# A change to a kernel

A Trainium2 kernel in Tile. Each change is traced through the code before it is run; then its result is given, and at the end why.

## The inputs

The reference program's inputs, by name, type and shape:

~~~text
x: float32 [16, 64, 256]
ctx_1024: float32 [16, 1601, 256]
L0_xattn_Wq: float32 [256, 256]
L0_xattn_bq: float32 [256]
L0_xattn_Wk: float32 [256, 256]
L0_xattn_bk: float32 [256]
L0_xattn_Wv: float32 [256, 256]
L0_xattn_bv: float32 [256]
L0_xattn_Wo: float32 [256, 256]
L0_xattn_bo: float32 [256]
L0_attn_weight_q: float32 [256, 256]
L0_attn_weight_k: float32 [256, 256]
L0_attn_weight_v: float32 [256, 256]
L0_attn_theta: float32 [256]
L0_ffn_in_proj_w: float32 [768, 256]
L0_ffn_in_proj_b: float32 [768]
L0_ffn_out_proj_w: float32 [256, 256]
L0_ffn_out_proj_b: float32 [256]
L0_ffn_ln1_g: float32 [256]
L0_ffn_ln1_b: float32 [256]
L0_ffn_ln2_g: float32 [256]
L0_ffn_ln2_b: float32 [256]
L0_ffn_wg: float32 [256, 8]
L0_ffn_w1: float32 [8, 256, 1024]
L0_ffn_b1: float32 [8, 1024]
L0_ffn_w2: float32 [8, 1024, 256]
L0_ffn_b2: float32 [8, 256]
L1_xattn_norm_w: float32 [256]
L1_xattn_norm_b: float32 [256]
L1_xattn_norm1_w: float32 [256]
L1_xattn_norm1_b: float32 [256]
L1_xattn_Wq: float32 [256, 256]
L1_xattn_bq: float32 [256]
L1_xattn_Wk: float32 [256, 256]
L1_xattn_bk: float32 [256]
L1_xattn_Wv: float32 [256, 256]
L1_xattn_bv: float32 [256]
L1_xattn_Wo: float32 [256, 256]
L1_xattn_bo: float32 [256]
L1_attn_input_weights: float32 [256, 256]
L1_attn_xis: float32 [256]
L1_attn_proj_matrix: float32 [256, 256]
L1_ffn_q_node_w: float32 [15, 256]
L1_ffn_q_node_b: float32 [15]
L1_ffn_q_w1: float32 [16, 256, 64]
L1_ffn_q_b1: float32 [16, 64]
L1_ffn_q_w2: float32 [16, 64, 256]
L1_ffn_q_b2: float32 [16, 256]
L1_ffn_k_node_w: float32 [15, 256]
L1_ffn_k_node_b: float32 [15]
L1_ffn_k_w1: float32 [16, 256, 64]
L1_ffn_k_b1: float32 [16, 64]
L1_ffn_k_w2: float32 [16, 64, 256]
L1_ffn_k_b2: float32 [16, 256]
L1_ffn_v_node_w: float32 [15, 256]
L1_ffn_v_node_b: float32 [15]
L1_ffn_v_w1: float32 [16, 256, 64]
L1_ffn_v_b1: float32 [16, 64]
L1_ffn_v_w2: float32 [16, 64, 256]
L1_ffn_v_b2: float32 [16, 256]
~~~

## The kernel

This version passes the check below. Parts that the changes do not touch are left out, as marked.

~~~python
import math
from contextlib import ExitStack
import concourse.bass as bass
import concourse.tile as tile
from concourse import mybir
from concourse._compat import with_exitstack
from concourse.masks import make_identity
F32 = mybir.dt.float32
I32 = mybir.dt.int32
AF = mybir.ActivationFunctionType
ALU = mybir.AluOpType
AX = mybir.AxisListType
PSUM = bass.MemoryType.PSUM
P = 128
D = 256
B = 16
NQ = 64
NT = B * NQ
NB = NT // P
S = 1601
NC = 13
TAIL = S - 12 * P
SCH = [(0, 512), (512, 512), (1024, 512), (1536, S - 1536)]
PARTS = [(0, 4, 4 * P), (4, 3, 3 * P), (7, 3, 3 * P), (10, 3, S - 10 * P)]
NPART = len(PARTS)
KEY_STEPS = ((1, 0), (3, 0), (3, 1), (1, 1), (2, 0), (2, 1), (0, 0), (0, 1))
TURN_STEPS = ((3, 0), (3, 1), (1, 0), (1, 1), (2, 0), (2, 1), (0, 0), (0, 1))
VALUE_STEPS = (2, 1, 1, 2, 2, 2, 2, 1)
NEG = -3.0e38
MASKED = -1.0e30
EPS = 1e-5
GAMMA = 0.96875
TOP_K = 32
NE = 8
CAP = NT // NE
FF = 1024
COLS = {}
# ... lines 38 to 47 left out
NCOLS = _at
ROWS = ("L0_xattn_bo", "mha_bv", "mha_bo", "ln1_g", "ln1_b", "ln2_g", "ln2_b",
        "L1_bq", "L1_bv", "L1_bo", "xis")
NODES = 15
NROWS = len(ROWS) * D + 3 * NODES
# ... lines 53 to 74 left out
):
    nc = tc.nc
    const = ctx.enter_context(tc.tile_pool(name="const", bufs=1))
    small = ctx.enter_context(tc.tile_pool(name="small", bufs=3))
    def load_square(pool, src, n, name):
        t = pool.tile([P, n, 2, D], F32, name=name, tag=name)
        nc.gpsimd.dma_start(
            out=t.rearrange("p n c o -> p (n c) o"),
            in_=src.rearrange("(m p) o -> p m o", p=P),
        )
        return t
    X = const.tile([P, NB, D], F32, name="X")
    for k0 in (0, 4):
# ... lines 88 to 91 left out
    cols = const.tile([P, NCOLS], F32, name="cols")
    rows = const.tile([P, NROWS], F32, name="rows")
    def col(name, i):
        at, n = COLS[name]
        assert i < n
        return cols[:, at + i : at + i + 1]
    def row(name):
        at = ROWS.index(name) * D
        return rows[:, at : at + D]
    ident = const.tile([P, P], F32, name="ident")
    make_identity(nc, ident)
    ones = const.tile([P, P], F32, name="ones")
    nc.gpsimd.memset(ones, 1.0)
    eps = const.tile([P, 1], F32, name="eps")
    nc.gpsimd.memset(eps, EPS)
    eps2 = const.tile([P, 1], F32, name="eps2")
    nc.gpsimd.memset(eps2, EPS * EPS)
    nc.scalar.activation(small.tile([P, 1], F32, name="root"), eps, AF.Sqrt)
    turn = [0]
    def evacuate(dst, src):
        turn[0] += 1
        if turn[0] % 2:
            nc.scalar.copy(dst, src)
        else:
            nc.vector.tensor_copy(dst, src)
    def moments(src, k0, n, scale=1.0, bias=eps):
        st = small.tile([P, NB, 6], F32, name="ln_st", tag="ln_st")
        mv = small.tile([P, NB, 2], F32, name="ln_mv", tag="ln_mv")
        for k in range(n):
            nc.vector.bn_stats(out=st[:, k, :], in_=src[:, k0 + k, :])
            nc.vector.bn_aggr(out=mv[:, k, :], in_=st[:, k, :])
        rstd = small.tile([P, NB], F32, name="ln_rstd", tag="ln_rstd")
        nc.scalar.activation(rstd[:, 0:n], mv[:, 0:n, 1], AF.Sqrt, bias=bias, scale=scale)
        nc.vector.reciprocal(rstd[:, 0:n], rstd[:, 0:n])
        return mv, rstd
    HALVES = ((0, 4), (4, 4))
    def layernorm(dst, src, scale=1.0, bias=eps, halves=HALVES):
        for k0, n in halves:
            mv, rstd = moments(src, k0, n, scale, bias)
            for k in range(n):
                nc.vector.tensor_scalar(
                    dst[:, k0 + k, :], src[:, k0 + k, :], mv[:, k, 0:1], rstd[:, k : k + 1],
                    ALU.subtract, ALU.mult,
                )
    def transposed(src, pool, write, halves=(0, 1)):
        for half in halves:
            for c in range(2):
                ps = pool.tile([P, 512], F32, name="ps_t", tag="mm")
                for j in range(4):
                    nc.tensor.transpose(
                        ps[:, j * P : (j + 1) * P],
                        src[:, half * 4 + j, c * P : (c + 1) * P],
                        ident,
                    )
                write(c, half, ps)
    def to_cols(dst):
        def write(c, half, ps):
            evacuate(dst[:, c, half * 512 : (half + 1) * 512], ps)
        return write
    def project_T(pool, w, src, write, halves=(0, 1)):
        for half in halves:
            for oc in range(2):
                ps = pool.tile([P, 512], F32, name="ps_p", tag="mm")
                for dc in range(2):
                    nc.tensor.matmul(
                        ps,
                        lhsT=w[:, dc, oc * P : (oc + 1) * P],
                        rhs=src[:, dc, half * 512 : (half + 1) * 512],
                        start=(dc == 0),
                        stop=(dc == 1),
                    )
                write(oc, half, ps)
    def project(pool, w, src, write):
        for k in range(NB):
            ps = pool.tile([P, D], F32, name="ps_n", tag="mm")
            for dc in range(2):
                nc.tensor.matmul(
                    ps,
                    lhsT=src[:, dc, k * P : (k + 1) * P],
                    rhs=w[:, dc, :],
                    start=(dc == 0),
                    stop=(dc == 1),
                )
            write(k, ps)
    def biased(dst, name):
        def write(oc, half, ps):
            nc.scalar.activation(
                dst[:, oc, half * 512 : (half + 1) * 512], ps, AF.Identity, bias=col(name, oc)
            )
        return write
    def load_mem(pool, b):
        t = pool.tile([P, NC, D], F32, name="memt", tag="memt")
        nc.sync.dma_start(
            out=t[:, 0:12, :], in_=mem[b, 0 : 12 * P, :].rearrange("(c p) d -> p c d", p=P)
        )
        nc.sync.dma_start(out=t[0:TAIL, 12, :], in_=mem[b, 12 * P : S, :])
        return t
    def chunk(c):
        return P if c < 12 else TAIL
    with ExitStack() as ph:
        wp = ph.enter_context(tc.tile_pool(name="x0_w", bufs=1))
        act = ph.enter_context(tc.tile_pool(name="x0_act", bufs=1))
        memp = ph.enter_context(tc.tile_pool(name="x0_mem", bufs=6))
        work = ph.enter_context(tc.tile_pool(name="x0_work", bufs=2))
        ps_s = ph.enter_context(tc.tile_pool(name="x0_ps_s", bufs=1, space=PSUM))
        ps_m = ph.enter_context(tc.tile_pool(name="x0_ps_m", bufs=3, space=PSUM))
        ps_u = ph.enter_context(tc.tile_pool(name="x0_ps_u", bufs=1, space=PSUM))
# ... lines 199 to 201 left out
        def turned_pair(k, mems, memTs):
            for h in range(2):
                mems.append(load_mem(memp, 2 * k + h))
                memTs.append(work.tile([P, 2, S], F32, name="mT", tag="mT"))
            for n0, n in SCH:
                for h in range(2):
                    for dc in range(2):
                        pt = ps_m.tile([P, 512], F32, name="pt", tag="mm")
# ... lines 210 to 218 left out
        xnT = act.tile([P, 2, NT], F32, name="xnT", tag="b")
        qT = act.tile([P, 2, NT], F32, name="qT", tag="c")
        qbk = act.tile([P, NB], F32, name="qbk", tag="qbk")
        qkTs = []
        latest = [None]
        def queries(half):
            xn = act.tile([P, NB // 2, D], F32, name="xn", tag=f"a{half}")
# ... lines 226 to 232 left out
            for c in range(2):
                pt = ps_m.tile([P, 512], F32, name="ps_t", tag="mm")
# ... lines 235 to 240 left out
            qkT = act.tile([P, 2, NT // 2], F32, name="qkT", tag=f"a{half}")
            qkTs.append(qkT)
            project_T(ps_m, wk, qT, lambda oc, _, ps: evacuate(qkT[:, oc, :], ps), (half,))
            ps = ps_m.tile([P, NB // 2], F32, name="ps_b", tag="mm")
# ... lines 245 to 257 left out
        for _ in turned_pair(0, first_mems, first_memTs):
            pass
        nc.sync.dma_start(out=rows, in_=rows_in.partition_broadcast(P))
        UT = act.tile([P, 2, NT], F32, name="UT", tag="b")
        def scored_pair(k, memTs, sco):
            sc = ps_s.tile([P, 2048], F32, name="sc", tag="sc")
# ... lines 264 to 279 left out
        def choose(sco):
            left = work.tile([P, S], F32, name="left", tag="left", bufs=1)
            pr = work.tile([P, S], F32, name="pr", tag="pr")
            top = small.tile([P, TOP_K], F32, name="top", tag="top")
            nmax = small.tile([P, 1], F32, name="nmax", tag="nmax")
# ... lines 285 to 292 left out
            e32 = small.tile([P, TOP_K], F32, name="e32", tag="e32")
            tot = small.tile([P, 1], F32, name="tot", tag="tot")
            nc.scalar.activation(e32, top, AF.Exp, bias=nmax, accum_out=tot)
            rtot = small.tile([P, 1], F32, name="rtot", tag="rtot")
# ... lines 297 to 301 left out
        def gather(k, mems, pr, rtot):
            aT = work.tile([P, NC, P], F32, name="aT", tag="aT", bufs=1)
            for c0 in range(0, NC, 4):
                pt = ps_m.tile([P, 512], F32, name="pt", tag="mm")
# ... lines 306 to 318 left out
            pu = ps_u.tile([P, D], F32, name="pu", tag="pu")
# ... lines 320 to 330 left out
            un = work.tile([P, D], F32, name="un", tag="un")
            nc.vector.tensor_scalar(un, pu, rtot, None, ALU.mult)
            pt = ps_m.tile([P, D], F32, name="pt2", tag="mm")
# ... lines 334 to 342 left out
        for k in range(NB + 2):
            last = gather(k - 2, *chosen.pop(k - 2)) if k >= 2 else iter(())
            if k < NB:
# ... lines 346 to 350 left out
                sco = work.tile([P, S], F32, name="sco", tag="sco", bufs=1)
# ... lines 352 to 361 left out
        cT = act.tile([P, 2, NT], F32, name="cT", tag="c")
        project_T(ps_m, wvT, UT, biased(cT, "L0_xattn_bv"))
        def add0(k, ps):
            nc.vector.tensor_tensor(X[:, k, :], X[:, k, :], row("L0_xattn_bo"), ALU.add)
            nc.vector.tensor_tensor(X[:, k, :], X[:, k, :], ps, ALU.add)
# ... lines 367 to 369 left out
    wp = x1.enter_context(tc.tile_pool(name="x1_w", bufs=1))
    memp = x1.enter_context(tc.tile_pool(name="x1_mem", bufs=2))
    kvp = x1.enter_context(tc.tile_pool(name="x1_kv", bufs=2))
    early = ExitStack()
    ps_early = early.enter_context(tc.tile_pool(name="x1_ps_e", bufs=2, space=PSUM))
    w_x = load_square(wp, w_x1, 4, "w_x")
    wq, wk, wv, wo = (w_x[:, i, :, :] for i in range(4))
    def normalise(mt):
        st = small.tile([P, NC, 6], F32, name="m_st", tag="m_st")
        mv = small.tile([P, NC, 2], F32, name="m_mv", tag="m_mv")
        nc.gpsimd.memset(mv[:, 12, :], 1.0)
        for c in range(NC):
            m = chunk(c)
            nc.vector.bn_stats(out=st[0:m, c, :], in_=mt[0:m, c, :])
            nc.vector.bn_aggr(out=mv[0:m, c, :], in_=st[0:m, c, :])
            yield
        sd = small.tile([P, NC], F32, name="m_sd", tag="m_sd")
        nc.scalar.activation(sd, mv[:, :, 1], AF.Sqrt, bias=eps)
        rstd = small.tile([P, NC], F32, name="m_rstd", tag="m_rstd")
        nc.vector.reciprocal(rstd, sd)
        nmean = small.tile([P, NC], F32, name="m_nmean", tag="m_nmean")
        nc.gpsimd.tensor_scalar(nmean, mv[:, :, 0], -1.0, None, ALU.mult)
        for c in range(NC):
            m = chunk(c)
            nc.gpsimd.tensor_scalar(
                mt[0:m, c, :], mt[0:m, c, :], nmean[0:m, c : c + 1], rstd[0:m, c : c + 1],
                ALU.add, ALU.mult,
            )
            yield
    def turned_mem(mt, mT, pool):
        for part, dc in TURN_STEPS:
            c0, nch, n = PARTS[part]
            pt = pool.tile([P, 512], F32, name="pt", tag="mm")
# ... lines 403 to 414 left out
    def new_mT():
        return kvp.tile([P, 2, S], F32, name="mT", tag="mT")
    def keys(mT, kT, pool):
        for part, oc in KEY_STEPS:
            c0, _, n = PARTS[part]
            n0 = c0 * P
            ps = pool.tile([P, 512], F32, name="ps_k", tag="mm")
# ... lines 422 to 434 left out
    def values(mT, v, pool, copy):
        c0 = 0
        for n in VALUE_STEPS:
            m = chunk(c0)
            ps = pool.tile([P, 2, D], F32, name="ps_v", tag="mm")
# ... lines 440 to 453 left out
    def new_kv(b):
        pool = kvs_of[b % 2]
        return (
            pool.tile([P, 2, S], F32, name="kT", tag="kT"),
            pool.tile([P, NC, D], F32, name="v", tag="v"),
        )
    mems, mTs, kvs, kvs_of = {}, {}, {}, {}
    def fetch(b):
        mems[b] = load_mem(memp, b)
        return normalise(mems[b])
    def run(steps):
        for _ in steps:
            pass
    kvs_of[0] = x1.enter_context(tc.tile_pool(name="x1_kv0", bufs=1))
    with ExitStack() as ph:
        wp = ph.enter_context(tc.tile_pool(name="rt_w", bufs=1))
        act = ph.enter_context(tc.tile_pool(name="rt_act", bufs=1))
        ps_m = ph.enter_context(tc.tile_pool(name="rt_ps", bufs=6, space=PSUM))
        w = load_square(wp, w_ret, 3, "w_ret")
        diff = act.tile([P, P], F32, name="diff")
# ... lines 474 to 477 left out
        decay = act.tile([P, P], F32, name="decay")
        nc.scalar.activation(decay, diff, AF.Exp, scale=math.log(GAMMA))
# ... lines 480 to 484 left out
        pos = act.tile([P, NQ], F32, name="pos")
# ... lines 486 to 489 left out
        thetas = act.tile([P, 2, NQ], F32, name="thetas")
# ... lines 491 to 495 left out
        xn = act.tile([P, NB, D], F32, name="xn")
        layernorm(xn, X)
        xnT = act.tile([P, 2, NT], F32, name="xnT")
        transposed(xn, ps_m, to_cols(xnT))
        def turned(dst):
            def write(oc, half, ps):
                nc.vector.tensor_tensor(
                    dst[:, oc, half * 512 : (half + 1) * 512].rearrange("p (b t) -> p b t", t=NQ),
                    ps.rearrange("p (b t) -> p b t", t=NQ),
                    thetas[:, oc, :].unsqueeze(1).to_broadcast([P, 8, NQ]),
                    ALU.mult,
                )
            return write
        qT = act.tile([P, 2, NT], F32, name="qT")
        kT = act.tile([P, 2, NT], F32, name="kT")
        v = act.tile([P, NB, D], F32, name="v")
# ... lines 512 to 514 left out
        sT = act.tile([P, NB, P], F32, name="sT")
        for g in range(2):
            ps = ps_m.tile([P, 4, P], F32, name="ps_r", tag="mm")
# ... lines 518 to 531 left out
        for k in range(NB):
            ps = ps_m.tile([P, D], F32, name="ps_o", tag="mm")
            nc.tensor.matmul(ps, lhsT=sT[:, k, :], rhs=v[:, k, :], start=True, stop=True)
            nc.vector.tensor_tensor(X[:, k, :], X[:, k, :], ps, ALU.add)
    with ExitStack() as ph:
        wp = ph.enter_context(tc.tile_pool(name="ff_w", bufs=1))
        keep = ph.enter_context(tc.tile_pool(name="ff_keep", bufs=1))
        dram = ph.enter_context(
            tc.tile_pool(name="ff_dram", bufs=1, space=bass.MemoryType.DRAM)
        )
        ps_m = ph.enter_context(tc.tile_pool(name="ff_ps", bufs=2, space=PSUM))
        w = load_square(wp, w_mha, 4, "w_mha")
        wg = wp.tile([P, 2, NE], F32, name="wg")
        nc.gpsimd.dma_start(out=wg, in_=w_gate.rearrange("(c p) e -> p c e", p=P))
        disp = dram.tile([2 * NT, D], F32, name="disp")
        done = dram.tile([NT, D], F32, name="done")
        zero = wp.tile([P, D], F32, name="zero")
        nc.gpsimd.memset(zero, 0.0)
        nc.sync.dma_start(
            out=disp[0:NT, :].rearrange("(e p) d -> p e d", p=P),
            in_=zero.unsqueeze(1).to_broadcast([P, NE, D]),
        )
        xa = keep.tile([P, NB, D], F32, name="xa")
        layernorm(xa, X)
        y1 = keep.tile([P, NB, D], F32, name="y1")
        with ExitStack() as sub:
            act = sub.enter_context(tc.tile_pool(name="mha_act", bufs=1))
            work = sub.enter_context(tc.tile_pool(name="mha_work", bufs=2))
            ps_e = sub.enter_context(tc.tile_pool(name="mha_ps_e", bufs=2, space=PSUM))
            ps_o = sub.enter_context(tc.tile_pool(name="mha_ps_o", bufs=2, space=PSUM))
            same = act.tile([P, 8, 16], F32, name="same")
# ... lines 563 to 572 left out
            xaT = act.tile([P, 2, NT], F32, name="xaT")
            def by_position(c, half, ps):
                evacuate(
                    xaT[:, c, :].rearrange("p (n l) -> p l n", l=B)[:, half * 8 : (half + 1) * 8, :],
                    ps.rearrange("p (l n) -> p l n", n=NQ),
                )
            transposed(xa, ps_m, by_position)
            qT = act.tile([P, 2, NT], F32, name="qT")
            kT = act.tile([P, 2, NT], F32, name="kT")
            v = act.tile([P, NB, D], F32, name="v")
# ... lines 583 to 588 left out
            oT = act.tile([P, 2, NT], F32, name="oT")
            for gg in range(NB // 2):
                aTs = []
                for par, pool in ((0, ps_e), (1, ps_o)):
                    ps = pool.tile([P, 4, P], F32, name="ps_h", tag="sc")
# ... lines 594 to 603 left out
                    sm = work.tile([P, 4, P], F32, name="sm", tag=f"sm{par}")
                    nc.vector.scalar_tensor_tensor(sm, ps, 0.125, same4, ALU.mult, ALU.add)
                    mx = small.tile([P, 4], F32, name="mx", tag="mx")
# ... lines 607 to 611 left out
                    su = small.tile([P, 4], F32, name="su", tag="su")
                    nc.vector.reduce_sum(out=su, in_=sm, axis=AX.X)
                    rs = small.tile([P, 4], F32, name="rs", tag="rs")
# ... lines 615 to 618 left out
                    pt = ps_m.tile([P, 4, P], F32, name="pt", tag="mm")
                    for i in range(4):
                        nc.tensor.transpose(pt[:, i, :], sm[:, i, :], ident)
                    aT = work.tile([P, 4, P], F32, name="aT", tag=f"aT{par}")
                    evacuate(aT, pt)
                    aTs.append(aT)
                po = ps_m.tile([P, 2, 2, P], F32, name="po", tag="mm")
# ... lines 626 to 641 left out
            def add_mha(k, ps):
                nc.vector.tensor_tensor(xa[:, k, :], xa[:, k, :], row("mha_bo"), ALU.add)
                nc.vector.tensor_tensor(xa[:, k, :], xa[:, k, :], ps, ALU.add)
            project(ps_m, w[:, 3, :, :], oT, add_mha)
        def scaled(dst, src, g, then):
            for k0, n in HALVES:
                mv, rstd = moments(src, k0, n)
                for k in range(n):
                    nc.vector.scalar_tensor_tensor(
                        dst[:, k0 + k, :], src[:, k0 + k, :], mv[:, k, 0:1], row(g),
                        ALU.subtract, ALU.mult,
                    )
                    then(k0 + k, rstd[:, k : k + 1])
        def shifted(k, rstd):
            nc.vector.scalar_tensor_tensor(
                y1[:, k, :], y1[:, k, :], rstd, row("ln1_b"), ALU.mult, ALU.add
            )
        scaled(y1, xa, "ln1_g", shifted)
# ... lines 660 to 662 left out
        with ExitStack() as sub:
            act = sub.enter_context(tc.tile_pool(name="moe_act", bufs=1))
            work = sub.enter_context(tc.tile_pool(name="moe_work", bufs=2))
            ew = sub.enter_context(tc.tile_pool(name="moe_ew", bufs=2))
            ps_x = sub.enter_context(tc.tile_pool(name="moe_ps", bufs=4, space=PSUM))
            def load_expert(e):
                w1 = ew.tile([P, 2, FF], F32, name="w1", tag="w1")
                nc.sync.dma_start(out=w1, in_=moe_w1[e].rearrange("(c p) f -> p c f", p=P))
                w2 = ew.tile([P, 8, D], F32, name="w2", tag="w2")
                nc.sync.dma_start(out=w2, in_=moe_w2[e].rearrange("(c p) d -> p c d", p=P))
                b2 = ew.tile([1, D], F32, name="b2", tag="b2")
                nc.sync.dma_start(out=b2, in_=moe_b2[e : e + 1, :])
                return w1, w2, b2
            experts = {e: load_expert(e) for e in range(2)}
            spare = act.tile([P, NB], F32, name="spare")
# ... lines 678 to 681 left out
            rank = act.tile([P, NE], F32, name="rank")
# ... lines 683 to 686 left out
            before = act.tile([P, P], F32, name="before")
# ... lines 688 to 692 left out
            y1T = act.tile([P, 2, NT], F32, name="y1T", tag="y1T")
            transposed(y1, ps_x, to_cols(y1T))
            ps = ps_x.tile([P, NB, NE], F32, name="ps_g", tag="mm")
# ... lines 696 to 705 left out
            gates = act.tile(wide, F32, name="gates")
            mx = act.tile([P, NB], F32, name="gmx")
            nc.vector.reduce_max(out=mx, in_=ps, axis=AX.X)
            nc.vector.tensor_tensor(gates, ps, mx.unsqueeze(2).to_broadcast(wide), ALU.subtract)
            nc.scalar.activation(gates, gates, AF.Exp)
            gs = act.tile([P, NB], F32, name="gs")
            nc.vector.reduce_sum(out=gs, in_=gates, axis=AX.X)
            nc.vector.reciprocal(gs, gs)
            nc.vector.tensor_tensor(gates, gates, gs.unsqueeze(2).to_broadcast(wide), ALU.mult)
            gval = act.tile([P, NB], F32, name="gval")
            nc.vector.reduce_max(out=gval, in_=gates, axis=AX.X)
            ranks = rank.unsqueeze(1).to_broadcast(wide)
            cand = act.tile(wide, F32, name="cand")
            nc.vector.tensor_tensor(cand, gates, gval.unsqueeze(2).to_broadcast(wide), ALU.is_equal)
            nc.vector.tensor_tensor(cand, cand, ranks, ALU.mult)
            first = act.tile([P, NB], F32, name="first")
            nc.vector.reduce_max(out=first, in_=cand, axis=AX.X)
            mask = act.tile(wide, F32, name="mask")
            nc.vector.tensor_tensor(mask, first.unsqueeze(2).to_broadcast(wide), ranks, ALU.is_equal)
            ps = ps_x.tile([P, NB, NE], F32, name="ps_c", tag="mm")
# ... lines 726 to 735 left out
            loc = act.tile([P, NB], F32, name="loc")
            nc.vector.reduce_sum(out=loc, in_=cand, axis=AX.X)
            slot = act.tile([P, NB], F32, name="slot")
            nc.vector.tensor_scalar(slot, first, -float(CAP), float(NE * CAP), ALU.mult, ALU.add)
            nc.vector.tensor_tensor(slot, slot, loc, ALU.add)
            fits = act.tile([P, NB], F32, name="fits")
            nc.vector.tensor_scalar(fits, loc, float(CAP), None, ALU.is_lt)
            nc.vector.tensor_tensor(slot, slot, spare, ALU.subtract)
            nc.vector.tensor_tensor(slot, slot, fits, ALU.mult)
            nc.vector.tensor_tensor(slot, slot, spare, ALU.add)
            to_row = act.tile([P, NB], I32, name="to_row")
            nc.vector.tensor_copy(to_row, slot)
            nc.vector.tensor_scalar(slot, slot, float(NT - 1), None, ALU.min)
            from_row = act.tile([P, NB], I32, name="from_row")
            nc.vector.tensor_copy(from_row, slot)
            nc.vector.tensor_tensor(gval, gval, fits, ALU.mult)
            dsp = act.tile([P, NE, D], F32, name="dsp", tag="y1T")
            for k in range(NB):
                nc.gpsimd.indirect_dma_start(
                    out=disp, out_offset=bass.IndirectOffsetOnAxis(ap=to_row[:, k : k + 1], axis=0),
                    in_=y1[:, k, :], in_offset=None,
                )
            nc.sync.dma_start(out=dsp, in_=disp[0:NT, :].rearrange("(e p) d -> p e d", p=P))
            dT = act.tile([P, 2, NT], F32, name="dT")
            transposed(dsp, ps_x, to_cols(dT))
            b1_at = COLS["moe_b1"][0]
            for e in range(NE):
                w1, w2, b2 = experts.pop(e) if e in experts else load_expert(e)
                hT = work.tile([P, 8, CAP], F32, name="hT", tag="hT")
                for g in range(2):
                    ps = ps_x.tile([P, 4, CAP], F32, name="ps_h", tag="mm")
# ... lines 767 to 781 left out
                ps = ps_x.tile([P, D], F32, name="ps_y", tag="mm")
                for f in range(8):
                    nc.tensor.matmul(
                        ps, lhsT=hT[:, f, :], rhs=w2[:, f, :], start=(f == 0), stop=False
                    )
                nc.tensor.matmul(ps, lhsT=ones[0:1, :], rhs=b2, start=False, stop=True)
                ye = work.tile([P, D], F32, name="ye", tag="ye")
                nc.scalar.copy(ye, ps)
                nc.scalar.dma_start(out=done[e * CAP : (e + 1) * CAP, :], in_=ye)
            for k in range(NB):
                back = work.tile([P, D], F32, name="back", tag="back", bufs=4)
                nc.gpsimd.indirect_dma_start(
                    out=back, out_offset=None, in_=done,
                    in_offset=bass.IndirectOffsetOnAxis(ap=from_row[:, k : k + 1], axis=0),
                )
                nc.vector.scalar_tensor_tensor(
                    y1[:, k, :], back, gval[:, k : k + 1], y1[:, k, :], ALU.mult, ALU.add
                )
        def joined(k, rstd):
            nc.vector.scalar_tensor_tensor(
                X[:, k, :], xa[:, k, :], rstd, X[:, k, :], ALU.mult, ALU.add
            )
        scaled(xa, y1, "ln2_g", joined)
# ... lines 805 to 816 left out
    with x1 as ph:
        kvs_of[1] = ph.enter_context(tc.tile_pool(name="x1_kv1", bufs=1))
        act = ph.enter_context(tc.tile_pool(name="x1_act", bufs=1))
        work = ph.enter_context(tc.tile_pool(name="x1_work", bufs=2))
        dram = ph.enter_context(
            tc.tile_pool(name="x1_dram", bufs=1, space=bass.MemoryType.DRAM)
        )
        ps_s = ph.enter_context(tc.tile_pool(name="x1_ps_s", bufs=1, space=PSUM))
        ps_m = ph.enter_context(tc.tile_pool(name="x1_ps_m", bufs=4, space=PSUM))
        even = act.tile([P, 1], F32, name="even")
# ... lines 827 to 829 left out
        odd = act.tile([P, 1], F32, name="odd")
        nc.vector.tensor_scalar(odd, even, -1.0, 0.25, ALU.mult, ALU.add)
        halves = (even, odd)
        hbias = act.tile([P, 2, 2], F32, name="hbias")
        for oc in range(2):
            for h in range(2):
                nc.vector.tensor_tensor(
                    hbias[:, oc, h : h + 1], col("L1_bq", oc), halves[h], ALU.mult
                )
        qn = act.tile([P, NB, D], F32, name="qn", tag="b")
        layernorm(qn, X, 1.0 + EPS, eps2)
        qnT = act.tile([P, 2, NT], F32, name="qnT", tag="a")
        def normed(dst, wname, bname):
            def write(c, half, ps):
                nc.scalar.activation(
                    dst[:, c, half * 512 : (half + 1) * 512], ps, AF.Identity,
                    bias=col(bname, c), scale=col(wname, c),
                )
            return write
        transposed(qn, ps_m, normed(qnT, "L1_norm_w", "L1_norm_b"))
        qh = act.tile([P, 2, B, 2, NQ], F32, name="qh", tag="qh")
        def head_pairs(oc, half, ps):
            for h in range(2):
                nc.scalar.activation(
                    qh[:, oc, half * 8 : (half + 1) * 8, h, :],
                    ps.rearrange("p (b q) -> p b q", q=NQ),
                    AF.Identity, bias=hbias[:, oc, h : h + 1], scale=halves[h],
                )
        project_T(ps_m, wq, qnT, head_pairs)
        bqv = act.tile([P, D], F32, name="bqv")
        nc.gpsimd.tensor_tensor(bqv, row("L1_bq"), row("L1_bv"), ALU.add)
        qnat = act.tile([P, NB, D], F32, name="qnat", tag="b")
        project(
            ps_m, wq, qnT,
            lambda k, ps: nc.vector.tensor_tensor(qnat[:, k, :], ps, bqv, ALU.add),
        )
        o = act.tile([P, NB, D], F32, name="o", tag="a")
        def score(b, oc, part, kT):
            c0, nch, n = PARTS[part]
            scs = [ps_s.tile([P, 512], F32, name=f"sc{j}", tag=f"sc{j}") for j in range(4)]
            for j in range(4):
                rs = slice(32 * j, 32 * j + 32)
                nc.tensor.matmul(
                    scs[j][:, 0:n],
                    lhsT=qh[rs, oc, b, :, :],
                    rhs=kT[rs, oc, c0 * P : c0 * P + n],
                    start=True,
                    stop=True,
                )
            return scs
        def exponent(j, oc, part, sc, nmax, tot):
            n = PARTS[part][2]
            blk = oc * 4 + j
            nm = nmax[:, blk, part : part + 1]
            nc.vector.reduce_max(out=nm, in_=sc[:, 0:n], axis=AX.X, negate=True)
            aj = work.tile([P, 512], F32, name="a", tag=f"a{j}", bufs=2)
            nc.scalar.activation(
                aj[:, 0:n], sc[:, 0:n], AF.Exp, bias=nm, accum_out=tot[:, blk, part : part + 1]
            )
            return aj
        def turn_over(part, a):
            c0, nch, n = PARTS[part]
            aTs = []
            for c in range(nch):
                m = chunk(c0 + c)
                pt = ps_m.tile([P, 512], F32, name="pt", tag="mm")
                for j in range(4):
                    nc.tensor.transpose(
                        pt[0:m, j * P : (j + 1) * P], a[j][:, c * P : c * P + m], ident
                    )
                aT = work.tile([P, 512], F32, name="aT", tag="aT", bufs=5)
                if c == 1:
                    nc.scalar.copy(aT[0:m, :], pt[0:m, :])
                else:
                    nc.vector.tensor_copy(aT[0:m, :], pt[0:m, :])
                aTs.append(aT)
            return aTs
        def weigh(oc, part, aTs, v, pos):
            c0, nch, n = PARTS[part]
            po = ps_m.tile([P, P], F32, name="po", tag="mm")
            for c in range(nch):
# ... lines 911 to 921 left out
        by_head = dram.tile([B, 16, NQ, 16], F32, name="by_head")
        def collect(b, pos, nmax, tot):
            k, lo = b // 2, (b % 2) * NQ
            wide = [P, 8, NPART]
            low = small.tile([P, 8], F32, name="low", tag="low")
            nc.vector.tensor_reduce(out=low, in_=nmax, axis=AX.X, op=ALU.min)
            wt = small.tile(wide, F32, name="wt", tag="wt")
# ... lines 929 to 931 left out
            parts = work.tile([P, NPART, 8, 16], F32, name="parts", tag="parts", bufs=1)
            yield
            low = small.tile([P, 8], F32, name="low", tag="low")
# ... lines 935 to 938 left out
            for a0 in range(0, NPART, 2):
                pt = ps_m.tile([P, 512], F32, name="pt3", tag="mm")
# ... lines 941 to 954 left out
            both = work.tile([P, 2, 8, 16], F32, name="both", tag="both", bufs=1)
# ... lines 956 to 969 left out
        units = [(b, part, oc) for b in range(B) for part in range(NPART) for oc in range(2)]
# ... lines 971 to 974 left out
        with tc.manual_schedule(engines=order):
            for u in range(len(units) + 1):
                now = units[u] if u < len(units) else None
                if now is not None and now[1:] == (0, 0):
                    b = now[0]
                    pos = work.tile([P, NPART, 2, P], F32, name="pos", tag="pos", bufs=2)
                    nmax = small.tile([P, 8, NPART], F32, name="nmax", tag="nmax")
                    tot = small.tile([P, 8, NPART], F32, name="tot", tag="tot")
# ... lines 983 to 991 left out
                    if b + 3 < B:
                        norms = fetch(b + 3)
                if now is not None:
                    b, part, oc = now
                    kT, _, _, nmax, tot = state[b]
                    scs = score(b, oc, part, kT)
                next(made_k, None)
                new = []
                for j in range(4):
                    if now is not None:
                        new.append(exponent(j, oc, part, scs[j], nmax, tot))
                    if j == 1:
                        next(made_k, None)
                if u > 0:
                    aTs = turn_over(units[u - 1][1], a)
                next(made_v, None)
                if u % 8 in (1, 2, 3):
                    next(joining, None)
                if u % 8 >= 3:
                    for _ in range(4):
                        next(norms, None)
                if u % 8 == 7:
                    run(norms)
                next(turns, None)
                if u > 0:
                    last = units[u - 1]
# ... lines 1018 to 1025 left out
        oh = act.tile([P, NB, D], F32, name="oh", tag="qh")
# ... lines 1027 to 1030 left out
        on = act.tile([P, NB, D], F32, name="on", tag="b")
        layernorm(on, oh)
        onT = act.tile([P, 2, NT], F32, name="onT", tag="a")
# ... lines 1034 to 1042 left out
    fw = ctx.enter_context(tc.tile_pool(name="fff_w", bufs=1))
    rf_w = load_square(fw, w_rf, 2, "w_rf")
    nodes = fw.tile([P, 2, 3 * NODES], F32, name="nodes")
    nc.gpsimd.dma_start(out=nodes, in_=node_wT.rearrange("(c p) n -> p c n", p=P))
    fw1 = fw.tile([P, 3, 2, NT], F32, name="fw1")
    fw2 = fw.tile([P, 3, 8, D], F32, name="fw2")
# ... lines 1049 to 1051 left out
    fb2 = fw.tile([16, 3, D], F32, name="fb2")
    nc.gpsimd.dma_start(out=fb2, in_=fff_b2.rearrange("f l o -> l f o"))
    with ExitStack() as ph:
        act = ph.enter_context(tc.tile_pool(name="rf_act", bufs=1))
        ps_m = ph.enter_context(tc.tile_pool(name="rf_ps", bufs=6, space=PSUM))
        iwT, gT = rf_w[:, 0, :, :], rf_w[:, 1, :, :]
        nc.vector.tensor_tensor(gT, gT, row("xis").unsqueeze(1).to_broadcast([P, 2, D]), ALU.mult)
        nab = act.tile([1, D], F32, name="nab")
# ... lines 1060 to 1062 left out
        xn = act.tile([P, NB, D], F32, name="xn")
        layernorm(xn, X)
        xnT = act.tile([P, 2, NT], F32, name="xnT")
        transposed(xn, ps_m, to_cols(xnT))
        sq = act.tile([P, 2, NT], F32, name="sq")
        nrm = act.tile([1, NT], F32, name="nrm")
        def features(dst, src, n):
            nc.scalar.activation(sq[:, :, 0:n], src, AF.Square)
            for n0 in range(0, n, 512):
                nn = min(512, n - n0)
                ps = ps_m.tile([1, 512], F32, name="ps_q", tag="mm")
# ... lines 1074 to 1079 left out
                for rc in range(2):
                    pf = ps_m.tile([P, 512], F32, name="pf", tag="mm")
# ... lines 1082 to 1096 left out
        wfT = act.tile([P, 2, D], F32, name="wfT")
        features(wfT, iwT, D)
        fT = act.tile([P, 2, NT], F32, name="fT")
# ... lines 1100 to 1106 left out
    with ExitStack() as ph:
        act = ph.enter_context(tc.tile_pool(name="ft_act", bufs=1))
        work = ph.enter_context(tc.tile_pool(name="ft_work", bufs=3))
        hid = ph.enter_context(tc.tile_pool(name="ft_hid", bufs=2))
        ps_m = ph.enter_context(tc.tile_pool(name="ft_ps", bufs=6, space=PSUM))
        node = act.tile([P, NODES], F32, name="node")
# ... lines 1113 to 1116 left out
        leaf_no = act.tile([16, 1], F32, name="leaf_no")
# ... lines 1118 to 1121 left out
        leaf_of = act.tile([P, 8], F32, name="leaf_of")
# ... lines 1123 to 1127 left out
        probs = act.tile([P, NB, P], F32, name="probs")
        nc.gpsimd.memset(probs, 0.0)
        xn = act.tile([P, NB, D], F32, name="xn")
        layernorm(xn, X)
        xnT = act.tile([P, 2, NT], F32, name="xnT")
        transposed(xn, ps_m, to_cols(xnT))
        n3 = 3 * NODES
        ps = ps_m.tile([P, NB, n3], F32, name="ps_t2", tag="mm")
# ... lines 1136 to 1144 left out
        way = act.tile([P, NB * 3, NODES], F32, name="way")
# ... lines 1146 to 1151 left out
        cur = act.tile([P, NB * 3], F32, name="cur")
        bit = act.tile([P, NB * 3], F32, name="bit")
        at = act.tile(wide, F32, name="at")
        nc.vector.tensor_scalar(cur, way[:, :, 0], 1.0, None, ALU.add)
        for _ in range(3):
# ... lines 1157 to 1166 left out
        qT = act.tile([P, 2, NT], F32, name="qT")
        kT = act.tile([P, 2, NT], F32, name="kT")
        v = act.tile([P, NB, D], F32, name="v")
        for f, name in enumerate("qkv"):
            leafb = work.tile([P, NT], F32, name="leafb", tag="leafb", bufs=2)
            sel = work.tile([16, NT], F32, name="sel", tag="sel", bufs=2)
            for half in range(2):
                ps = ps_m.tile([P, 4, P], F32, name="ps_l", tag="mm")
                for j in range(4):
                    k = half * 4 + j
                    dg = work.tile([P, P], F32, name="dg", tag="dg")
# ... lines 1178 to 1183 left out
            for half in range(2):
                cs = slice(half * 512, (half + 1) * 512)
                hT = hid.tile([P, 8, 512], F32, name="hT", tag="hT")
                for m in range(8):
                    ps = ps_m.tile([P, 512], F32, name="ps_h", tag="mm")
# ... lines 1189 to 1196 left out
                    r = work.tile([P, 512], F32, name="r", tag="r")
# ... lines 1198 to 1202 left out
                if name != "v":
                    for oc in range(2):
                        ocs = slice(oc * P, (oc + 1) * P)
                        ps = ps_m.tile([P, 512], F32, name="ps_o2", tag="mm")
# ... lines 1207 to 1215 left out
                else:
                    for j in range(4):
                        k = half * 4 + j
                        ps = ps_m.tile([P, D], F32, name="ps_v", tag="mm")
# ... lines 1220 to 1229 left out
        ps = ps_m.tile([P, NB, NQ], F32, name="ps_s", tag="mm")
# ... lines 1231 to 1241 left out
        mx = act.tile([P, NB], F32, name="mx")
        nc.vector.reduce_max(out=mx, in_=ps, axis=AX.X)
        sm = act.tile([P, NB, NQ], F32, name="sm")
# ... lines 1245 to 1250 left out
        rs = act.tile([P, NB], F32, name="rs")
        nc.vector.reduce_sum(out=rs, in_=probs, axis=AX.X)
        nc.vector.reciprocal(rs, rs)
        aT = act.tile([P, NB, P], F32, name="aT")
        for g in range(2):
            pt = ps_m.tile([P, 4, P], F32, name="pt", tag="mm")
# ... lines 1257 to 1259 left out
        for k in range(NB):
            ps = ps_m.tile([P, D], F32, name="ps_f", tag="mm")
            nc.tensor.matmul(ps, lhsT=aT[:, k, :], rhs=v[:, k, :], start=True, stop=True)
            y = work.tile([P, D], F32, name="y", tag="y")
# ... lines 1264 to 1269 left out
    def by_partition(v):
        return np.reshape(v, (-1, P)).T
# ... lines 1272 to 1321 left out
def kernel(**inputs):
# ... lines 1323 to 1327 left out
    for name, a in _laid_out({k: np.asarray(v) for k, v in inputs.items()}).items():
        a = np.ascontiguousarray(a)
        arrays[f"in_{name}_dram"] = a
        args.append(
            nc.dram_tensor(
# ... lines 1333 to 1335 left out
    args.append(nc.dram_tensor("out_0_dram", (NT, D), F32, kind="ExternalOutput").ap())
# ... lines 1337 to 1341 left out
~~~

## The check

Each version is built for the chip and then run in the instruction-level simulator with its race detector on. The run must end, and the outputs must be finite and agree with the reference within bounds. A version can fail by a data race, a semaphore race, a deadlock, NaN or inf, wrong values, a read of memory that it has not written, or a refusal by the build. The simulator fills memory that was never written with NaN and refuses most reads of bytes that still belong to an earlier tile. Tile gives a tile its slot at its first write; tiles of one tag take their slots in the order in which the code first writes them, while other ready work may be reordered; a deadlock over slots is found when the kernel is built.

## Change 1, to the kernel above

~~~diff
--- before.py
+++ after.py
@@ -125,10 +125,21 @@
         nc.vector.reciprocal(rstd[:, 0:n], rstd[:, 0:n])
         return mv, rstd
     HALVES = ((0, 4), (4, 4))
-    def layernorm(dst, src, scale=1.0, bias=eps, halves=HALVES):
+    def layernorm(dst, src, scale=1.0, bias=eps, halves=HALVES, shared=False):
         for k0, n in halves:
             mv, rstd = moments(src, k0, n, scale, bias)
+            if shared:
+                off = small.tile([P, NB], F32, name="ln_off", tag="ln_off")
+                nc.vector.scalar_tensor_tensor(
+                    off[:, 0:n], mv[:, 0:n, 0], -1.0, rstd[:, 0:n], ALU.mult, ALU.mult
+                )
             for k in range(n):
+                if shared and k % 2:
+                    nc.scalar.activation(
+                        dst[:, k0 + k, :], src[:, k0 + k, :], AF.Identity,
+                        bias=off[:, k : k + 1], scale=rstd[:, k : k + 1],
+                    )
+                    continue
                 nc.vector.tensor_scalar(
                     dst[:, k0 + k, :], src[:, k0 + k, :], mv[:, k, 0:1], rstd[:, k : k + 1],
                     ALU.subtract, ALU.mult,
@@ -383,10 +394,18 @@
             nc.vector.bn_stats(out=st[0:m, c, :], in_=mt[0:m, c, :])
             nc.vector.bn_aggr(out=mv[0:m, c, :], in_=st[0:m, c, :])
             yield
-        sd = small.tile([P, NC], F32, name="m_sd", tag="m_sd")
-        nc.scalar.activation(sd, mv[:, :, 1], AF.Sqrt, bias=eps)
-        rstd = small.tile([P, NC], F32, name="m_rstd", tag="m_rstd")
-        nc.vector.reciprocal(rstd, sd)
+        var = small.tile([P, NC], F32, name="m_var", tag="m_var", bufs=2)
+        nc.gpsimd.tensor_scalar(var, mv[:, :, 1], EPS, None, ALU.add)
+        rstd = small.tile([P, NC], F32, name="m_rstd", tag="m_rstd", bufs=2)
+        nc.gpsimd.tensor_scalar(
+            rstd.bitcast(I32), var.bitcast(I32), -0.5, float(0x5F3759DF), ALU.mult, ALU.add
+        )
+        sq = small.tile([P, NC], F32, name="m_sq", tag="m_sq", bufs=2)
+        for _ in range(3):
+            nc.gpsimd.tensor_tensor(sq, rstd, rstd, ALU.mult)
+            nc.gpsimd.tensor_tensor(sq, sq, var, ALU.mult)
+            nc.gpsimd.tensor_scalar(sq, sq, -0.5, 1.5, ALU.mult, ALU.add)
+            nc.gpsimd.tensor_tensor(rstd, rstd, sq, ALU.mult)
         nmean = small.tile([P, NC], F32, name="m_nmean", tag="m_nmean")
         nc.gpsimd.tensor_scalar(nmean, mv[:, :, 0], -1.0, None, ALU.mult)
         for c in range(NC):
@@ -554,6 +573,8 @@
         xa = keep.tile([P, NB, D], F32, name="xa")
         layernorm(xa, X)
         y1 = keep.tile([P, NB, D], F32, name="y1")
+        gval = keep.tile([P, NB], F32, name="gval")
+        from_row = keep.tile([P, NB], I32, name="from_row")
         with ExitStack() as sub:
             act = sub.enter_context(tc.tile_pool(name="mha_act", bufs=1))
             work = sub.enter_context(tc.tile_pool(name="mha_work", bufs=2))
@@ -643,8 +664,8 @@
                 nc.vector.tensor_tensor(xa[:, k, :], xa[:, k, :], row("mha_bo"), ALU.add)
                 nc.vector.tensor_tensor(xa[:, k, :], xa[:, k, :], ps, ALU.add)
             project(ps_m, w[:, 3, :, :], oT, add_mha)
-        def scaled(dst, src, g, then):
-            for k0, n in HALVES:
+        def scaled(dst, src, g, then, halves=HALVES):
+            for k0, n in halves:
                 mv, rstd = moments(src, k0, n)
                 for k in range(n):
                     nc.vector.scalar_tensor_tensor(
@@ -712,7 +733,6 @@
             nc.vector.reduce_sum(out=gs, in_=gates, axis=AX.X)
             nc.vector.reciprocal(gs, gs)
             nc.vector.tensor_tensor(gates, gates, gs.unsqueeze(2).to_broadcast(wide), ALU.mult)
-            gval = act.tile([P, NB], F32, name="gval")
             nc.vector.reduce_max(out=gval, in_=gates, axis=AX.X)
             ranks = rank.unsqueeze(1).to_broadcast(wide)
             cand = act.tile(wide, F32, name="cand")
@@ -746,16 +766,30 @@
             to_row = act.tile([P, NB], I32, name="to_row")
             nc.vector.tensor_copy(to_row, slot)
             nc.vector.tensor_scalar(slot, slot, float(NT - 1), None, ALU.min)
-            from_row = act.tile([P, NB], I32, name="from_row")
             nc.vector.tensor_copy(from_row, slot)
             nc.vector.tensor_tensor(gval, gval, fits, ALU.mult)
             dsp = act.tile([P, NE, D], F32, name="dsp", tag="y1T")
+            sent = []
             for k in range(NB):
-                nc.gpsimd.indirect_dma_start(
+                sent.append(nc.gpsimd.indirect_dma_start(
                     out=disp, out_offset=bass.IndirectOffsetOnAxis(ap=to_row[:, k : k + 1], axis=0),
                     in_=y1[:, k, :], in_offset=None,
-                )
-            nc.sync.dma_start(out=dsp, in_=disp[0:NT, :].rearrange("(e p) d -> p e d", p=P))
+                ).ins)
+                for other in sent[:-1]:
+                    tc.declare_no_dep(sent[-1], other, reason="rows of disp")
+            for queue, (e0, n) in zip((nc.sync, nc.scalar), HALVES):
+                read = queue.dma_start(
+                    out=dsp[:, e0 : e0 + n, :],
+                    in_=disp[e0 * P : (e0 + n) * P, :].rearrange("(e p) d -> p e d", p=P),
+                ).ins
+                for one in sent:
+                    tc.add_manual_dep(
+                        read, one.name,
+                        mybir.DependencyInfo(
+                            mybir.DependencyClass.Sync, mybir.DependencyReason.DATA
+                        ),
+                        reason="rows of disp",
+                    )
             dT = act.tile([P, 2, NT], F32, name="dT")
             transposed(dsp, ps_x, to_cols(dT))
             b1_at = COLS["moe_b1"][0]
@@ -788,20 +822,21 @@
                 ye = work.tile([P, D], F32, name="ye", tag="ye")
                 nc.scalar.copy(ye, ps)
                 nc.scalar.dma_start(out=done[e * CAP : (e + 1) * CAP, :], in_=ye)
-            for k in range(NB):
-                back = work.tile([P, D], F32, name="back", tag="back", bufs=4)
-                nc.gpsimd.indirect_dma_start(
-                    out=back, out_offset=None, in_=done,
-                    in_offset=bass.IndirectOffsetOnAxis(ap=from_row[:, k : k + 1], axis=0),
-                )
+            def joined(k, rstd):
                 nc.vector.scalar_tensor_tensor(
-                    y1[:, k, :], back, gval[:, k : k + 1], y1[:, k, :], ALU.mult, ALU.add
-                )
-        def joined(k, rstd):
-            nc.vector.scalar_tensor_tensor(
-                X[:, k, :], xa[:, k, :], rstd, X[:, k, :], ALU.mult, ALU.add
-            )
-        scaled(xa, y1, "ln2_g", joined)
+                    X[:, k, :], xa[:, k, :], rstd, X[:, k, :], ALU.mult, ALU.add
+                )
+            for half in HALVES:
+                for k in range(half[0], half[0] + half[1]):
+                    back = work.tile([P, D], F32, name="back", tag="back", bufs=4)
+                    nc.gpsimd.indirect_dma_start(
+                        out=back, out_offset=None, in_=done,
+                        in_offset=bass.IndirectOffsetOnAxis(ap=from_row[:, k : k + 1], axis=0),
+                    )
+                    nc.vector.scalar_tensor_tensor(
+                        y1[:, k, :], back, gval[:, k : k + 1], y1[:, k, :], ALU.mult, ALU.add
+                    )
+                scaled(xa, y1, "ln2_g", joined, (half,))
     for b in range(2):
         run(fetch(b))
     for b in range(2):
@@ -837,7 +872,9 @@
                     hbias[:, oc, h : h + 1], col("L1_bq", oc), halves[h], ALU.mult
                 )
         qn = act.tile([P, NB, D], F32, name="qn", tag="b")
-        layernorm(qn, X, 1.0 + EPS, eps2)
+        with tc.high_priority():
+            layernorm(qn, X, 1.0 + EPS, eps2, HALVES[0:1], True)
+        layernorm(qn, X, 1.0 + EPS, eps2, HALVES[1:2], True)
         qnT = act.tile([P, 2, NT], F32, name="qnT", tag="a")
         def normed(dst, wname, bname):
             def write(c, half, ps):
@@ -846,7 +883,6 @@
                     bias=col(bname, c), scale=col(wname, c),
                 )
             return write
-        transposed(qn, ps_m, normed(qnT, "L1_norm_w", "L1_norm_b"))
         qh = act.tile([P, 2, B, 2, NQ], F32, name="qh", tag="qh")
         def head_pairs(oc, half, ps):
             for h in range(2):
@@ -855,7 +891,9 @@
                     ps.rearrange("p (b q) -> p b q", q=NQ),
                     AF.Identity, bias=hbias[:, oc, h : h + 1], scale=halves[h],
                 )
-        project_T(ps_m, wq, qnT, head_pairs)
+        for half in range(2):
+            transposed(qn, ps_m, normed(qnT, "L1_norm_w", "L1_norm_b"), (half,))
+            project_T(ps_m, wq, qnT, head_pairs, (half,))
         bqv = act.tile([P, D], F32, name="bqv")
         nc.gpsimd.tensor_tensor(bqv, row("L1_bq"), row("L1_bv"), ALU.add)
         qnat = act.tile([P, NB, D], F32, name="qnat", tag="b")
@@ -877,17 +915,20 @@
                     stop=True,
                 )
             return scs
-        def exponent(j, oc, part, sc, nmax, tot):
+        def negmax(j, oc, part, sc, nmax):
+            n = PARTS[part][2]
+            nm = nmax[:, oc * 4 + j, part : part + 1]
+            nc.vector.reduce_max(out=nm, in_=sc[:, 0:n], axis=AX.X, negate=True)
+            return nm
+        def exponent(j, oc, part, sc, nm, tot):
             n = PARTS[part][2]
             blk = oc * 4 + j
-            nm = nmax[:, blk, part : part + 1]
-            nc.vector.reduce_max(out=nm, in_=sc[:, 0:n], axis=AX.X, negate=True)
             aj = work.tile([P, 512], F32, name="a", tag=f"a{j}", bufs=2)
             nc.scalar.activation(
                 aj[:, 0:n], sc[:, 0:n], AF.Exp, bias=nm, accum_out=tot[:, blk, part : part + 1]
             )
             return aj
-        def turn_over(part, a):
+        def turn_over(part, a, then):
             c0, nch, n = PARTS[part]
             aTs = []
             for c in range(nch):
@@ -900,6 +941,7 @@
                 aT = work.tile([P, 512], F32, name="aT", tag="aT", bufs=5)
                 if c == 1:
                     nc.scalar.copy(aT[0:m, :], pt[0:m, :])
+                    then()
                 else:
                     nc.vector.tensor_copy(aT[0:m, :], pt[0:m, :])
                 aTs.append(aT)
@@ -996,14 +1038,21 @@
                     kT, _, _, nmax, tot = state[b]
                     scs = score(b, oc, part, kT)
                 next(made_k, None)
-                new = []
-                for j in range(4):
+                new, nms = [], []
+                if now is not None:
+                    for j in range(4):
+                        nms.append(negmax(j, oc, part, scs[j], nmax))
+                def weights(j):
                     if now is not None:
-                        new.append(exponent(j, oc, part, scs[j], nmax, tot))
-                    if j == 1:
-                        next(made_k, None)
+                        new.append(exponent(j, oc, part, scs[j], nms[j], tot))
+                weights(0)
+                next(made_k, None)
+                weights(1)
+                weights(2)
                 if u > 0:
-                    aTs = turn_over(units[u - 1][1], a)
+                    aTs = turn_over(units[u - 1][1], a, lambda: weights(3))
+                else:
+                    weights(3)
                 next(made_v, None)
                 if u % 8 in (1, 2, 3):
                     next(joining, None)
~~~

### Trace

1. Hunks in order.
- `layernorm`: flag `shared`; new tile `off` (tag `ln_off`); odd k goes to ScalarE with pointer `bias` and `scale`.
- `normalise`: Sqrt and reciprocal replaced by a GpSimd bit-trick seed and three Newton steps; tags `m_var`, `m_rstd`, `m_sq`, bufs=2.
- `gval`, `from_row` move from `moe_act` to `ff_keep`.
- `scaled` takes `halves`.
- Two old allocations go; the eight scatters into `disp` are declared independent; the read into `dsp` becomes two DMAs (sync, scalar) with manual deps.
- Gather, `joined` and `scaled` run per half inside the MoE scope.
- `qn` layernorm per half, the first under `high_priority`; transposes and projection per half.
- `exponent` splits off `negmax`; `turn_over` calls `then()` at c == 1; `weights(3)` moves there.

2. Shared layernorm. `off = mean * -1 * rstd`, and the activation gives `x*rstd + off = (x - mean)*rstd`. For half (4,4), `moments` writes `mv[:, 0:4]` and `rstd[:, 0:4]`; `off[:, 0:n]` covers columns 0..3, read at k = 1, 3. All operands are fp32 SBUF from partition 0. VectorE writes blocks 4, 6 and ScalarE blocks 5, 7 of `qn`, disjoint bytes. The algebra and the indices hold.

3. Newton inputs. Does `var` read unwritten bytes? TAIL = 1601 - 1536 = 65, so `bn_aggr` writes only partitions 0..64 of chunk 12. `nc.gpsimd.memset(mv[:, 12, :], 1.0)` fills the rest, giving var = 1.00001 there. All 13 columns are written before the read.

4. Seed. Input and output are int32 views in SBUF, legal memory for GpSimd. The Trainium skill page "GPSIMD Engine Reference" states that the ordinary elementwise path computes in fp32. For var = 1.0 the bits are 0x3F800000 = 1065353216; times -0.5 gives -532676608; plus 1597463007 gives 1064786399, below 2^31. The fp32 spacing near 1.6e9 is 128, so the seed is off by about 128 of 2^23 mantissa steps, 1.5e-5 relative. The seed reads as about 0.966. With error e going to 1.5e²: 3.4e-2, 1.7e-3, 4.6e-6, then fp32 rounding. The first plain read of `rstd` follows its write through `rstd.bitcast(I32)`, same tile and bytes. Each partition reads only itself, so no Q7 core reads another core's data. Slots: one tile per tag per call, and `run(norms)` ends a call before the next `fetch`; two slots suffice.

5. `gval`, `from_row`. `reduce_max(out=gval...)` and `tensor_copy(from_row, slot)` still write them before any read. The growth is 32 bytes each per partition.

6. Do the scatters overlap? A token that fits gets `slot = 1024 - 128*first + loc` with loc < 128; one that does not gets `spare`. `disp` has 2*NT = 2048 rows, room for one spare row per token. The lines that fill `rank`, `spare` and the count in `cand` are left out, so uniqueness is not shown, only consistent with that size. The static operand is another matter: each scatter has `out=disp`, the whole tile. In the old code Tile chained the eight as write-after-write. After `declare_no_dep`, scatter k (k = 1..7) has no edge to scatters 0..k-1: 28 pairs. The Trainium skill page "DMA: Bandwidth & Descriptors" states that two DMAs on one engine and queue are not ordered and that only the completion semaphore orders them. So the eight writes are unordered. Their real rows are distinct if the indices are unique, so no byte is written twice. Whether the detector judges an indirect DMA by resolved rows or by the named tile, the Trainium skill does not say. This stays the open risk.

7. Did the chain carry another wait? The zero fill `nc.sync.dma_start(out=disp[0:NT, :]...)` writes rows 0..1023, which the scatters overwrite. Scatter 0 has a write-after-write edge on it. For scatter 1, the tracker may record only the last writer, scatter 0, and that edge is the one removed. Then scatters 1..7 have no direct edge to the fill. All eight are issued from the GpSimd queue; the DMA page places a semaphore wait on the issuing sequencer before dispatch. If scatter 0 is issued first, its wait on the fill holds back the others. All eight need `to_row`, become ready together, and are traced in order k = 0..7. Further, `declare_no_dep` is called after the instruction is traced and names only scatter pairs. The fill is then ordered before every scatter unless the scheduler puts another ahead of scatter 0.

8. Reads of `disp`. Half (0,4) reads rows 0..511 into `dsp[:, 0:4]`, half (4,4) rows 512..1023 into `dsp[:, 4:8]`. `for one in sent: tc.add_manual_dep(read, one.name, Sync...)` gives each read a wait on all eight scatters; the argument order matters, and the waiting instruction comes first, the name of the producer second. If reversed, the edge would oppose the tracked read-after-write edge and form a cycle; the form object-then-name with `read` traced last matches waiting on earlier work. `dsp` shares tag `y1T` with bufs=1; both 8 KiB, and `y1T`'s readers precede the gating, so the slot frees.

9. Gather per half. k = 0..3 take four `back` slots, `scaled` reads `y1[:, 0:4]` after they are updated, writes `xa[:, 0:4]`, and `joined` updates `X`. k = 4..7 reuse slots already released by VectorE. `from_row` is clamped to 1023 and all eight experts write `done`. `joined` and `scaled` use only `keep`, `const` and `small` tiles.

10. Per-half projection. `transposed(..., (0,))` reads `qn[:, 0:4]` and writes `qnT[:, c, 0:512]` for c = 0, 1; `project_T(..., (0,))` reads exactly those columns. `qh` is defined before its first use. `mm` tiles are freed by ScalarE writes in trace order.

11. Unit loop. nch is 4, 3, 3, 3, so c == 1 occurs in every `turn_over` and `weights(3)` runs once, appending as `new[3]`. u = 0 takes the else branch. At u = 128, `now` is None and `weights` does nothing. Tag `a3`, bufs=2: unit u's tile is written while unit u-1's is read by transposes at c = 2, 3: two live. Cycle? ScalarE order: exp 0, 1, 2, copy of c = 1, exp 3. The copy needs transposes c = 1, which need a `mm` slot. PE order: scores u, key steps, transposes. `score` of u needs `sc3` released by exp 3 of u-1, which needs only PE work of trip u-1. VectorE does four `negmax`, then the c = 0 copy; none waits on later ScalarE work. `keys`, `weigh` and `order` are left out. `sc3` is read by VectorE, then ScalarE through `nm`, in order.

12. Weighing. No fault is certain on the printed lines. The riskiest new access is the set of unordered scatters into `disp` (steps 6, 7); the readers are closed by the `add_manual_dep` loop and the writers by distinct rows, which rests partly on unseen lines. A data race report is the leading alternative, then a build refusal of the int32 GpSimd `tensor_scalar`. A pass is forecast, narrowly.

Verdict before the run: it passes the check (chance of passing: 57 in 100).

### Result

The version passed the check. It also gave the right result on a Trainium2 chip.

## Why change 1 passed

A near version deadlocked:

~~~text
DeadlockException: Deadlock detected!
Tile m_mv_5839 (needed by I-5840, InstMemset from kernel.py::391) is waiting for a slot of tag 'm_mv' (without tag= or offset=, a tile's tag is its name) of pool 'small' (bufs=3); all of that tag's slots are held by m_mv_3802, m_mv_4481, m_mv_5160.
Tile memt_4168 (needed by I-4169, InstDMACopy from kernel.py::195) is waiting for a slot of tag 'memt' (without tag= or offset=, a tile's tag is its name) of pool 'x1_mem' (bufs=2); all of that tag's slots are held by memt_3287, memt_3555.
[cut]
~~~

From that version to this one:

~~~diff
--- before.py
+++ after.py
@@ -173,6 +173,6 @@
                     )
                 write(oc, half, ps)
-    def project(pool, w, src, write, blocks=range(NB)):
-        for k in blocks:
+    def project(pool, w, src, write):
+        for k in range(NB):
             ps = pool.tile([P, D], F32, name="ps_n", tag="mm")
             for dc in range(2):
@@ -892,15 +892,14 @@
                     AF.Identity, bias=hbias[:, oc, h : h + 1], scale=halves[h],
                 )
+        for half in range(2):
+            transposed(qn, ps_m, normed(qnT, "L1_norm_w", "L1_norm_b"), (half,))
+            project_T(ps_m, wq, qnT, head_pairs, (half,))
         bqv = act.tile([P, D], F32, name="bqv")
         nc.gpsimd.tensor_tensor(bqv, row("L1_bq"), row("L1_bv"), ALU.add)
         qnat = act.tile([P, NB, D], F32, name="qnat", tag="b")
-        for half, (k0, n) in enumerate(HALVES):
-            transposed(qn, ps_m, normed(qnT, "L1_norm_w", "L1_norm_b"), (half,))
-            project_T(ps_m, wq, qnT, head_pairs, (half,))
-            project(
-                ps_m, wq, qnT,
-                lambda k, ps: nc.vector.tensor_tensor(qnat[:, k, :], ps, bqv, ALU.add),
-                range(k0, k0 + n),
-            )
+        project(
+            ps_m, wq, qnT,
+            lambda k, ps: nc.vector.tensor_tensor(qnat[:, k, :], ps, bqv, ALU.add),
+        )
         o = act.tile([P, NB, D], F32, name="o", tag="a")
         def score(b, oc, part, kT):
~~~

The tight place is tag `"b"` of pool `x1_act`, which has `bufs=1` and holds both `qn` and `qnat`. By the stated rule, `qnat` gets the slot at its first write, once every reader of `qn` is done. In this version the loop `for half in range(2): transposed(qn, ...)` issues all reads of `qn` before `project(ps_m, wq, qnT, ...)` begins, so the slot frees in time.

The near version called `project` for `range(k0, k0 + n)` inside the half loop. Half 0 took 2 `ps_t`, 2 `ps_p`, then 4 `ps_n` tiles of tag `"mm"`, and `x1_ps_m` has `bufs=4`. Each `ps_n` is freed only by the `tensor_tensor` into `qnat`. That write waits for tag `"b"`, held by `qn` until half 1's transposes read `qn[:, 4:8]`, and those need a fifth `"mm"` slot. This closes a cycle.

The printed part of the message names `m_mv_5839` and `memt_4168` waiting for full tags; these are likely stuck behind that cycle, and the rest is cut.

The other risk was the eight scatters into `disp`. The `add_manual_dep` loop orders both reads after them. The DMA skill page requires unique indices within one DMA, and a wait on the writer's semaphore before a dependent read; uniqueness, within and across the eight scatters, rests on left-out lines. The detector raised nothing and the chip run was right.

The trace in hindsight. The pass was forecast without checking tag `"b"`, the place where the near version broke: step 10 covered columns and `mm` tiles but never `qn` and `qnat` sharing one slot. Steps 6 to 8 and 11 carried the forecast. One figure of step 4 is slightly off, without effect on the forecast: by its own rule 1.5 times (1.7e-3)² is 4.3e-6, not 4.6e-6. The counts 1065353216, 1064786399, 28 pairs, nch 4, 3, 3, 3 and u = 128 all recount.

Step 6 rested on left-out lines for `rank`, `spare` and `cand`; step 7 guessed at the dependency tracker; step 8 guessed the argument order; step 11 lacked `order`, `keys` and `weigh`. The result settles that the build accepts the int32 GpSimd `tensor_scalar` and that the detector accepts the unordered scatters for these inputs.

To carry over. When a phase is split into halves and interleaved, list the tiles that share a `bufs=1` tag and check that every read of the earlier tile is traced before the later tile's first write. Count the PSUM slots held by results waiting on that write.
